# A change to a kernel

A Trainium2 kernel in raw Bass. Each change is traced through the code before it is run; then its result is given, and at the end why.

## The inputs

From the reference program:

~~~python
kernel_name = 'mk_flamingo_gated_d1_seqx_r2_0bf9e9'
~~~

The reference program's inputs, by name, type and shape:

~~~text
x: float32 [16, 256, 1024]
ctx_512: float32 [16, 256, 256]
g_xattn: float32 [1]
g_ffn: float32 [1]
L0_ffn_w_cls: float32 [64, 1024]
L0_ffn_bias: float32 [64]
L0_ffn_w_gate_up: float32 [32, 1024, 1024]
L0_ffn_w_down: float32 [32, 512, 1024]
~~~

## The kernel

This version passes the check below. Parts that the changes do not touch are left out, as marked.

~~~python
from contextlib import ExitStack
import concourse.bass as bass
from concourse import mybir
F32 = mybir.dt.float32
F16 = mybir.dt.float16
I32 = mybir.dt.int32
U32 = mybir.dt.uint32
ALU = mybir.AluOpType
ACT = mybir.ActivationFunctionType
AXX = mybir.AxisListType.X
P = 128
D = 32
G = 4
KV = 8
NH = G * KV
S = 256
T2 = S // P
H = NH * D
KB = H // P
NROUTED = 32
NALL = 64
TOPK = 8
CAP = 512
CT = CAP // P
UP_COLUMNS = {1: P, 2: 7 * P // 4, 3: 3 * P, 4: CAP}
# ... lines 26 to 30 left out
XS_SCALE = 64.0
C_SCALE = 16.0
W_SCALE = 256.0
A_SCALE = 32.0
# ... lines 35 to 40 stand in the diff
HALF = 1024
BLOCK_ORDER = (1, 2, 3, 0)
Y_BANK = (4, 0, 2, 4)
FREE = 2
Y_FREE = 8
LATE_BATCHES = 4
class Tally:
    def __init__(self, engine, sem, base=0):
        self.engine, self.sem, self.base, self.n = engine, sem, base, 0
    def add(self, instruction):
        instruction.then_inc(self.sem, 1)
        self.n += 1
        return self.base + self.n
    def wait(self, value=None):
        self.engine.wait_ge(self.sem, self.base + self.n if value is None else value)
    def close(self, steps):
        assert self.n == steps, (self.n, steps)
def gated_block_kernel(nc, x, ctx_512, g_xattn, g_ffn, w_cls, bias, w_gate_up, w_down, out, nb=16, ne=NROUTED):
    ntok = nb * S
    nq = ne + 1
    cut = nb - LATE_BATCHES
    x_v = x.rearrange("b (t p) h -> b p t h", p=P)
    c_v = ctx_512.rearrange("b (t p) h -> b p t h", p=P)
    o_v = out.rearrange("b (t p) h -> b p t h", p=P)
# ... lines 65 to 73 stand in the diff
        stack = [whole]
        def sb(name, shape, dt=F32):
            return stack[-1].enter_context(nc.sbuf_tensor(name, shape, dt))
        def sem(name):
            return whole.enter_context(nc.semaphore(name))
        psum = whole.enter_context(nc.psum_tensor("psum", [P, 8, 512], F32))
        ident = sb("ident", [P, P], F16)
        spare = sb("spare", [P, 5])
        filled = sb("filled", [1, NROUTED + 1], I32)
# ... lines 83 to 88 stand in the diff
        stack.append(first)
        x1 = sb("x1", [P, T2, H])
        xq = sb("xq", [P, T2, H])
        qf = sb("qf", [P, 2, 2, S])
        qh = sb("qh", [P, 2, 4, S], F16)
# ... lines 94 to 105 left out
        xs = sb("xs", [P, T2, 2, H], F16)
# ... lines 107 to 122 left out
        tg_ff = sb("tg_ff", [P, 1])
        bias_b = sb("bias_b", [P, NALL])
# ... lines 125 to 133 stand in the diff
        lexp = sb("lexp", [P, T2, NALL])
        lsum = sb("lsum", [P, T2])
        lrec = sb("lrec", [P, T2])
# ... lines 137 to 144 stand in the diff
        wsum = sb("wsum", [P, T2, 1])
        wzero = sb("wzero", [P, T2, 1])
        wrec = sb("wrec", [P, T2, 1])
        wfac = sb("wfac", [P, T2, 1])
        wtree = sb("wtree", [P, 2 * T2, NROUTED // 2])
        wpair = sb("wpair", [P, T2, 2])
        wroot = sb("wroot", [P, T2, 1])
        coef = sb("coef", [P, T2, NROUTED])
# ... lines 153 to 161 stand in the diff
        dest0 = sb("dest0", [P, 2, T2], I32)
        entry0 = sb("entry0", [P, 2, T2, 2], I32)
        wcraw = at[0:NALL, 0].rearrange("p h d -> p (h d)")
        wcpair = prob[0:NALL, 0, :].bitcast(F16).rearrange("p (u h) -> p u h", u=2)
# ... lines 166 to 181 stand in the diff
        ps_o = psum[:, 6, :].rearrange("p (t g d) -> p t g d", t=T2, g=G)
        X_BANK = (5, 7)
        ps_x = [psum[:, k, :] for k in X_BANK]
        ps_w16 = psum[:, 4, :].bitcast(F16)
        ps_x16 = [psum[:, k, :].bitcast(F16) for k in X_BANK]
        ps_gu = psum[:, 0:4, :].rearrange("p (r h) n -> p r h n", r=2)
        ps_g16 = [psum[:, 6, :].bitcast(F16), psum[:, 7, :].bitcast(F16)]
        ps_early16 = [psum[:, 0, :].bitcast(F16), psum[:, 1, :].bitcast(F16)]
# ... lines 190 to 195 left out
        x2_out, pairs_out = sem("x2_out"), sem("pairs_out")
        lists_set = sem("lists_set")
        lists_out = [sem("lists_out0"), sem("lists_out1")]
# ... lines 199 to 201 left out
        gathered = sem("gathered")
        first_in = [sem(f"first_in{c}") for c in range(CT)]
# ... lines 204 to 209 stand in the diff
        pool_order = sem("pool_order")
# ... lines 211 to 218 left out
        qlo_ready = sem("qlo_ready")
        khi_ready = sem("khi_ready")
        kd_ready = sem("kd_ready")
        x_full = sem("x_full")
# ... lines 223 to 233 left out
        mask_ready = sem("mask_ready")
        entry_ready = sem("entry_ready")
        list_ready = sem("list_ready")
# ... lines 237 to 244 left out
        y_full, y_free = sem("y_full"), sem("y_free")
        def on(b, lag):
            return not isinstance(b, int) or 0 <= b + lag < nb
        def at_step(b, n):
            return isinstance(b, int) and b == n
# ... lines 250 to 292 left out
        def early(b):
            return isinstance(b, int) and b >= nb
        def on_pool(b):
            return not (isinstance(b, int) and b >= nb - 3)
        def apart(b):
            return isinstance(b, int) and b >= nb - 2
        def is_first(b):
            return isinstance(b, int) and b == 0
# ... lines 301 to 309 left out
        def weights_of(e):
            return 0 if is_first(e) else e - 1
        def first_wait(eng):
            for c in range(CT):
                eng.wait_ge(first_in[c], 16)
        block = whole.enter_context(nc.Block())
        @block.sync
        def _(sp):
# ... lines 318 to 355 left out
            def maxima_rows(b, par, hf):
# ... lines 357 to 359 left out
                for part in range(2):
                    sp.dma_start(qs[96 + part:97 + part, par, hs:hs + NH // 2, :],
                                 mrow[16 * part:16 * part + 16, hf, :]).then_inc(mrow_in[hf], 16)
# ... lines 363 to 366 left out
            def store_x2(b):
                sp.wait_ge(x2_ready, b + 1)
# ... lines 369 to 375 stand in the diff
                    sp.wait_ge(x_full, of_r(b - 1, "L"))
                sp.dma_start_transpose(xt[:, t].rearrange("p a k s -> p (a k) s"),
                                       xs[:, t].rearrange("p a h -> p (a h)")).then_inc(xt_in[t], 16)
# ... lines 379 to 385 left out
            def step(b, par):
                if at_step(b, nb - 1):
                    for half_out in lists_out:
                        sp.wait_ge(half_out, 8 * T2 * TOPK * cut)
                    get_gslots(0, 0)
                    sp.dma_start(slots[:, 0], lists_v[0]).then_inc(slots_in[0], 16)
# ... lines 392 to 409 left out
                if on(b, 0):
# ... lines 411 to 416 stand in the diff
                    load_r(b)
# ... lines 418 to 442 left out
            def weights(e, i):
# ... lines 444 to 448 left out
                if i < FB:
                    for h in range(2):
                        sp.dma_start(wraw[:, i, h * HALF:(h + 1) * HALF].rearrange("p (k f) -> p k f", k=KB),
                                     gu_v[weights_of(e)][:, :, h, i * P:(i + 1) * P]).then_inc(w_in[i], 16)
                else:
                    for h in range(2):
                        sp.dma_start(wraw[:, i, h * 1024:(h + 1) * 1024].rearrange("p (k f) -> p k f", k=FB // 2),
                                     dn_v[weights_of(e)][:, 2 * h:2 * h + 2, (i - FB) * 512:(i - FB + 1) * 512]).then_inc(w_in[i], 16)
            def get_gslots(e, par):
                if isinstance(e, int) and e == 2:
                    first_wait(sp)
                elif not (isinstance(e, int) and e < 2):
                    sp.wait_ge(gathered, 16 * CT * (e - 2))
# ... lines 462 to 465 left out
            def step2(e, par, last):
# ... lines 467 to 472 stand in the diff
                    get_gslots(1, 1)
                    sp.dma_start(slots[:, 1], lists_v[1]).then_inc(slots_in[1], 16)
                    for half_out in lists_out:
                        sp.wait_ge(half_out, 8 * T2 * TOPK * nb)
# ... lines 477 to 487 left out
            sp.wait_ge(added, 16 * CT * nq)
        @block.gpsimd
        def _(pool):
            def const(ins):
                ins.then_inc(pool_order, 1)
                pool_n[0] += 1
                pool.wait_ge(pool_order, pool_n[0])
            pool_n = [0]
            const(pool.iota(empty[:], pattern=[[0, (NROUTED + 1) * CT], [0, 2]], base=int(NO_SLOT), channel_multiplier=0))
            pool.memset(ident[:], 0.0).then_inc(consts, 1)
            pool.wait_ge(consts, 1)
            const(pool.affine_select(out=ident[:], in_=ident[:], compare_op=ALU.not_equal, fill=1.0, base=0,
                                     pattern=[[-1, P]], channel_multiplier=1))
            const(pool.memset(ones[:], 1.0))
            const(pool.memset(identf[:], 0.0))
            const(pool.affine_select(out=identf[:], in_=identf[:], compare_op=ALU.not_equal, fill=1.0, base=0,
                                     pattern=[[-1, P]], channel_multiplier=1))
# ... lines 505 to 517 stand in the diff
            const(pool.memset(kd[:, :, :, 96:], 0.0))
            const(pool.memset(kd[:, :, :, 96:98], M_SCALE))
            pool.memset(half[:], -0.5).then_inc(consts, 1)
            pool.wait_ge(consts, 2)
            chain = const
# ... lines 523 to 529 left out
            def low_q(b, k):
                taken, n = q_taken(b, f"Q{k}")
                pool.wait_ge(taken, n)
                pool.tensor_tensor(ql[:, k // 2, 2 * (k % 2):2 * (k % 2) + 2], qf[:, k % 2],
                                   qh[:, k // 2, 2 * (k % 2):2 * (k % 2) + 2], ALU.subtract).then_inc(qlo_ready, 1)
            def max_pairs(b, hf):
# ... lines 536 to 538 left out
                chain(pool.tensor_scalar(mneg[:], mx[:, :, hf * 16:hf * 16 + 16], -1.0 / M_SCALE, None, ALU.mult))
                chain(pool.tensor_copy(mpair[:, hf, :, 0, :], mneg[:]))
                pool.tensor_tensor(mpair[:, hf, :, 1, :], mneg[:], mpair[:, hf, :, 0, :], ALU.subtract).then_inc(mpair_ready, 1)
            def factors(b):
# ... lines 543 to 548 stand in the diff
                for half_e in (8, 4, 2):
                    chain(pool.tensor_tensor(wtree[:, :, 0:half_e], wtree[:, :, 0:half_e], wtree[:, :, half_e:2 * half_e], ALU.add))
                chain(pool.tensor_tensor(wpair[:].rearrange("p t a -> p (t a)").unsqueeze(2), wtree[:, :, 0:1], wtree[:, :, 1:2], ALU.add))
                chain(pool.tensor_tensor(wsum[:], wpair[:, :, 0:1], wpair[:, :, 1:2], ALU.add))
                chain(pool.tensor_scalar(wsum[:], wsum[:], ROUTE_EPS, None, ALU.add))
                chain(pool.tensor_tensor(wroot[:, :, 0], wsum[:, :, 0], half[:], ALU.pow))
                chain(pool.tensor_tensor(wrec[:], wroot[:], wroot[:], ALU.mult))
                chain(pool.tensor_tensor(wzero[:], wpair[:, :, 1:2], wrec[:], ALU.mult))
# ... lines 557 to 583 stand in the diff
                pool.wait_ge(entry_ready, b + 1)
                if after is not None:
                    pool.wait_ge(v_full, after)
                for n in range(first, last):
                    pool.indirect_dma_start(
                        out=lists, out_offset=bass.IndirectOffsetOnAxis(ap=dest[:, par, n:n + 1].bitcast(U32), axis=0),
                        in_=entry[:, par, n, :], in_offset=None, bounds_check=(NROUTED + 1) * CAP - 1,
                        oob_is_err=False).then_inc(lists_out[par], 16)
            def scatter_first(b):
                pool.wait_ge(first_ready, b - nb + 3)
                for t in range(T2):
                    pool.indirect_dma_start(
                        out=lists, out_offset=bass.IndirectOffsetOnAxis(ap=dest0[:, b % 2, t:t + 1].bitcast(U32), axis=0),
                        in_=entry0[:, b % 2, t, :], in_offset=None, bounds_check=(NROUTED + 1) * CAP - 1,
                        oob_is_err=False).then_inc(first_out, 16)
# ... lines 599 to 604 stand in the diff
            def gather_rows(e, par):
# ... lines 606 to 631 stand in the diff
                    if kv == 5 and on(b, 1):
                        max_pairs(b + 1, 0)
                    if kv in Q_SLOT and on(b, 2):
                        low_q(b + 2, Q_SLOT[kv])
# ... lines 636 to 650 stand in the diff
                        scatter(b - 3, 1 - par, first, first + share[kv], 8 * b + kv - 2)
# ... lines 652 to 655 left out
            n0 = pool_n[0]
            def carry_wait(n):
# ... lines 658 to 671 stand in the diff
            def add(e, par, last):
                pool.wait_ge(slots_in[par], 8 * e + 16 if par == 0 else 8 * (e + 1))
                if not is_first(e):
                    pool.wait_ge(added, 16 * CT * e)
                for i, c in enumerate(BLOCK_ORDER):
                    pool.wait_ge(y_free, 8 * e + 2 * (i + 1) + Y_FREE)
                    carry_wait((CT + 1) * e + i + 2 - (max(0, e + 3 - nq) if isinstance(e, int) else 0))
                    pool.indirect_dma_start(
                        out=o_rows, out_offset=bass.IndirectOffsetOnAxis(ap=slots[:, par, c, 0:1].bitcast(U32), axis=0),
                        in_=ys[:, par, c, :], in_offset=None, bounds_check=ntok - 1, oob_is_err=False,
                        compute_op=ALU.add).then_inc(added, 16)
# ... lines 683 to 696 left out
        def _(act):
# ... lines 698 to 731 left out
            def q_stack(b, k):
# ... lines 733 to 738 left out
                rows = ps_x[x].rearrange("p (k s) -> p k s", k=2)
# ... lines 740 to 747 left out
            def router_exp(b):
                act.wait_ge(lneg_ready, b + 1)
                for t in range(T2):
                    act.activation(lexp[:, t], lg[:, t], ACT.Exp, bias=lneg[:, t:t + 1],
                                   scale=1.0 / (XS_SCALE * W_SCALE)).then_inc(lexp_ready, 1)
            def exps(b, kv, tt):
# ... lines 754 to 756 left out
                for pr in range(2):
                    act.wait_ge(t_full, 32 * b + 4 * kv + 2 * tt + pr + 1)
                    act.activation(prob[:, u, 512 * pr:512 * pr + 512], ps_t[:, pr], ACT.Exp,
                                   scale=1.0 / (XS_SCALE * C_SCALE * float(D) ** 0.5)).then_inc(t_free, 1)
# ... lines 761 to 766 left out
            def gu_hi(e, j, h):
# ... lines 768 to 771 left out
                act.activation(wgu[:, j, h, 0], wraw[:, j, h * HALF:(h + 1) * HALF], ACT.Copy,
                               scale=W_SCALE).then_inc(wgu_hi, 1)
            def dn_hi(e, n2):
# ... lines 775 to 777 left out
                act.activation(wdn[:, n2, 0], wraw[:, FB + n2], ACT.Copy, scale=W_SCALE).then_inc(wdn_hi, 1)
            def silu(e, j):
# ... lines 780 to 782 left out
                act.activation(sg[:, j % 2], ps_gu[:, j % 2, 0], ACT.Silu, scale=1.0 / (XS_SCALE * W_SCALE)).then_inc(sg_ready, 1)
# ... lines 784 to 789 left out
            def y_out(e, par, i, n2):
                c = BLOCK_ORDER[i]
# ... lines 792 to 799 stand in the diff
                        exps(b, kv, 0)
# ... lines 801 to 856 left out
            def take_second(u):
                c, part = u // 2, u % 2
# ... lines 859 to 906 left out
        def _(dve):
            setup = Tally(dve, dve_order)
            def link(ins, tally):
                tally.add(ins)
                tally.wait()
# ... lines 912 to 925 left out
            def carry_wait(tally):
                tally.add(dve.memset(spare[:, 0:1], 0.0))
# ... lines 928 to 930 left out
            def norm_var(which, tally):
# ... lines 932 to 936 left out
                scale = XS_SCALE ** -2
# ... lines 938 to 965 left out
            def residual(b, tally):
# ... lines 967 to 971 left out
                dve.scalar_tensor_tensor(out=x2[:].rearrange("p t h -> p (t h)"), in0=at[:].rearrange("p t h d -> p (t h d)"),
                                         scalar=tg_at[:], in1=xr[:].rearrange("p t h -> p (t h)"),
                                         op0=ALU.mult, op1=ALU.add).then_inc(x2_ready, 1)
# ... lines 975 to 977 left out
            def low_x(b, t):
                dve.wait_ge(xhi_ready, 4 * b + 2 * t + 2)
                dve.tensor_tensor(xs[:, t, 1], xn[:, t], xs[:, t, 0], ALU.subtract).then_inc(xs_ready, 1)
            def bc(ap, shape):
                return ap.to_broadcast(shape)
            def router_a(b, tally):
                x = x_bank("L", step_r(b, "L"))
                dve.wait_ge(x_full, of_r(b, "L"))
                dve.tensor_reduce(lg[:], ps_x[x][:, 0:2 * T2 * NALL].rearrange("p (t a e) -> p t e a", t=T2, a=2),
                                  AXX, ALU.add).then_inc(x_free[x], 1)
                dve.wait_ge(x_free[x], before("L", step_r(b, "L")) + 1)
                link(dve.tensor_reduce(lmax[:], lg[:], AXX, ALU.max), tally)
# ... lines 990 to 997 stand in the diff
                link(dve.tensor_tensor(biased[:], score[:], bc(bias_b[:].unsqueeze(1), [P, T2, NALL]), ALU.add), tally)
                carry_wait(tally)
                for t in range(T2):
# ... lines 1001 to 1018 stand in the diff
                tally.add(dve.tensor_reduce(wzero[:, :, 0], wsel[:, :, NROUTED:], AXX, ALU.add))
                tally.wait()
                link(dve.tensor_scalar(wsum[:], wsum[:], ROUTE_EPS, None, ALU.add), tally)
                link(dve.reciprocal(wrec[:], wsum[:]), tally)
                link(dve.tensor_tensor(wzero[:], wzero[:], wrec[:], ALU.mult), tally)
# ... lines 1024 to 1030 stand in the diff
                px = ps_x[x][:, 0:3 * NROUTED].rearrange("p (t e) -> p t e", t=3)
                link(dve.tensor_tensor(pos[:], px[:, 0:2], bc(carry[:].unsqueeze(1), [P, T2, NROUTED]), ALU.add), tally)
                dve.tensor_tensor(carry[:], px[:, 2], carry[:], ALU.add).then_inc(x_free[x], 1)
                tally.wait()
# ... lines 1035 to 1082 stand in the diff
                return orders(3) + own(3) * (b - 3)
            def gu_lo(e, j, h):
                dve.wait_ge(wgu_hi, 2 * FB * e + 2 * j + h + 1)
                dve.scalar_tensor_tensor(out=wgu[:, j, h, 1], in0=wraw[:, j, h * HALF:(h + 1) * HALF], scalar=W_SCALE,
                                         in1=wgu[:, j, h, 0], op0=ALU.mult, op1=ALU.subtract).then_inc(wgu_lo, 1)
            def dn_lo(e, n2):
                dve.wait_ge(wdn_hi, 2 * e + n2 + 1)
                dve.scalar_tensor_tensor(out=wdn[:, n2, 1], in0=wraw[:, FB + n2], scalar=W_SCALE, in1=wdn[:, n2, 0],
                                         op0=ALU.mult, op1=ALU.subtract).then_inc(wdn_lo, 1)
            def take_t(e, u):
                c, part = u // 2, u % 2
                dve.wait_ge(gt_full, 8 * e + u + 1)
                dve.tensor_copy(xgt[:, part, :, c * P:(c + 1) * P],
                                (ps_early16 if is_first(e) else ps_g16)[u % 2].rearrange("p (k t) -> p k t", k=KB)).then_inc(gt_free, 1)
            def gate_up(e, j):
# ... lines 1098 to 1102 left out
                dve.scalar_tensor_tensor(out=a32[:, j % 2], in0=ps_gu[:, j % 2, 1],
                                         scalar=A_SCALE / (XS_SCALE * W_SCALE), in1=sg[:, j % 2],
                                         op0=ALU.mult, op1=ALU.mult).then_inc(a32_ready, 1)
# ... lines 1106 to 1109 left out
            def step(b, par):
                tally = Tally(dve, dve_order, orders(b))
                def scored(kv, t):
                    if kv == 0 and on(b, 0):
                        maxima(b, KV - 1, t)
                    if kv > 0 and on(b, 1):
# ... lines 1116 to 1124 stand in the diff
                        stats_x(b - 1, 0, tally)
                    if kv == 4 and on(b, 2):
# ... lines 1127 to 1143 left out
                        gate_up(0, 2)
                    if kv == 7 and on(b, -2):
# ... lines 1146 to 1151 stand in the diff
                    if kv < 3 and on(b, -1):
                        heads_out(b - 1, kv + KV - 3, tally)
# ... lines 1154 to 1157 left out
                        norm_var(0, tally)
                    if kv == 1 and on(b, 2):
                        norm_shift(0, nth_norm1(b + 2))
                    if kv == 1 and at_step(b, nb - 2):
                        dve.wait_ge(x_full, of_q(nb - 1, "Q3"))
                        dve.memset(xg[:], 0.0).then_inc(xg_clear, 1)
                    if kv == 5 and at_step(b, -2):
                        constants()
                        router_rows()
                    if kv == 1 and at_step(b, nb):
# ... lines 1168 to 1236 left out
        def _(pe):
            pe.wait_ge(consts, 2)
            def router_rows():
                pe.wait_ge(setup_act, 2)
                pe.wait_ge(setup_dve, 3)
                for u in range(2):
                    if u:
                        pe.wait_ge(setup_dve, 4)
                    for k in range(KB):
                        mm = pe.transpose(ps_w16[:, k * NALL:(k + 1) * NALL], wcpair[:, u, k * P:(k + 1) * P], ident[0:NALL, 0:NALL])
# ... lines 1247 to 1262 left out
            def m_transpose(b, hf):
                pe.wait_ge(mpair_ready, 2 * b + hf + 1)
                px = take_bank(f"M{hf}", step_p(b, f"M{hf}"))
                for t in range(T2):
                    mm = pe.transpose(px[0:32, t * P:(t + 1) * P], mpair[:, hf, t].rearrange("p a h -> p (a h)"), ident[:])
                mm.then_inc(x_full, 1)
            def scores(b, par, kv, t):
# ... lines 1270 to 1273 left out
                for pr in range(2):
# ... lines 1275 to 1277 left out
                    for i in range(2):
                        h = head(kv, 2 * pr + i)
                        mm = pe.matmul(ps_s[:, pr, i * S:(i + 1) * S], qs[0:96, par, h, t * P:(t + 1) * P],
# ... lines 1281 to 1292 left out
            def values(b, par, kv, u):
# ... lines 1294 to 1300 left out
                for tt in range(2):
                    for i in range(2):
                        g = 2 * u + i
                        mm = pe.matmul(ps_v[VW * i:VW * (i + 1), u, :], vf[:, par, tt, kv, :],
# ... lines 1305 to 1307 left out
            def o_transpose(b, kv):
# ... lines 1309 to 1312 left out
                for t in range(T2):
                    for u in range(G // 2):
                        mm = pe.transpose(ps_o[:, t, 2 * u:2 * u + 2, :].rearrange("p g d -> p (g d)"),
                                          ot[:, kv % 2, u, t * P:(t + 1) * P], identf[:])
                mm.then_inc(o_full, 1)
            def logits(b):
                take_bank("L", b + 2)
                px = ps_x[x_bank("L", b + 2)]
                for t in range(T2):
                    pe.wait_ge(xt_in[t], 16 * (b + 1))
                    for part in range(2):
                        for k in range(KB):
                            mm = pe.matmul(px[:, t * 2 * NALL:(t + 1) * 2 * NALL], xt[:, t, part, k, :],
# ... lines 1326 to 1339 left out
            def t_rows(e, u, skipped=0):
                c, part = u // 2, u % 2
# ... lines 1342 to 1345 left out
                elif u == 0:
# ... lines 1347 to 1353 stand in the diff
                    if kv == 0 and on(b, 0):
# ... lines 1355 to 1397 left out
            def up_half(n, s, w, nt, h):
                pe.wait_ge(wgu_lo, 2 * n + h + 1)
                for k in range(KB):
                    for a, c in TERMS:
                        mm = pe.matmul(ps_gu[:, s, h, 0:UP_COLUMNS[nt]], w[:, a, k, :], xgt[:, c, k, 0:UP_COLUMNS[nt]],
# ... lines 1403 to 1421 left out
            def down_part(c, n2, k):
                i = BLOCK_ORDER.index(c)
                w = wdn[:, n2].rearrange("p a (k h) -> p a k h", k=FB)
                for a, o in ((0, 0), (1, 0), (0, 1)):
                    mm = pe.matmul(psum[:, Y_BANK[i] + n2, :], apair[:, o, k, c * P:(c + 1) * P], w[:, a, k, :],
# ... lines 1427 to 1524 left out
~~~

## The check

Each version is built for the chip and then run in the instruction-level simulator with its race detector on. The run must end, and the outputs must be finite and agree with the reference within bounds. A version can fail by a data race, a semaphore race, a deadlock, NaN or inf, wrong values, a read of memory that it has not written, or a refusal by the build. The simulator fills memory that was never written with NaN and refuses most reads of bytes that still belong to an earlier tile.

## Change 1, to the kernel above

~~~diff
--- before.py
+++ after.py
@@ -35,6 +35,7 @@
 M_SCALE = 32768.0
 VW = 2 * D
 NO_SLOT = float(1 << 20)
+XW = 2 * H + 2 * NROUTED
 FILLS = ["M1", "Q0", "L", "Q1", "M0", "Q2", "C", "Q3"]
 Q_SLOT = {3: 0, 4: 1, 6: 2}
 CHUNKS = FB + 2
@@ -65,9 +66,10 @@
     o_rows = out.rearrange("b s h -> (b s) h")
     gu_v = w_gate_up.rearrange("e (k p) (h f) -> e p k h f", p=P, h=2)
     dn_v = w_down.rearrange("e (k p) h -> e p k h", p=P)
-    pairs = nc.dram_tensor("pairs", [ntok, 2 * H], F16).ap()
+    pairs = nc.dram_tensor("pairs", [ntok, XW // 2], I32).ap()
     lists = nc.dram_tensor("lists", [(NROUTED + 1) * CAP, 2], I32).ap()
-    pairs_v = pairs.rearrange("(b t p) h -> b p t h", p=P, t=T2)
+    pairs_v = pairs[:, 0:H].rearrange("(b t p) h -> b p t h", p=P, t=T2)
+    coefs_v = pairs[:, H:XW // 2].rearrange("(b t p) h -> b p t h", p=P, t=T2)
     lists_v = lists.rearrange("(e c p) w -> e p c w", p=P, c=CT)
     lists_all = lists.rearrange("(p a) w -> p (a w)", p=P)
     with ExitStack() as whole:
@@ -83,6 +85,7 @@
         before_cut = sb("before_cut", [1, 1])
         nothing = sb("nothing", [P, 1])
         xgt = sb("xgt", [P, 2, KB, CAP], F16)
+        cexp = sb("cexp", [P, 2, CT, 1])
         gslots = sb("gslots", [P, 2, CT, 2], I32)
         slots = sb("slots", [P, 2, CT, 2], I32)
         first = ExitStack()
@@ -125,9 +128,7 @@
         identf = sb("identf", [P, P])
         tri = sb("tri", [P, P], F16)
         ones = sb("ones", [P, P], F16)
-        iota_e = sb("iota_e", [P, NROUTED])
         slot0 = sb("slot0", [P, NROUTED])
-        token = sb("token", [P, T2, TOPK])
         lg = sb("lg", [P, T2, NALL])
         lmax = sb("lmax", [P, T2])
         lneg = sb("lneg", [P, T2])
@@ -137,8 +138,6 @@
         score = sb("score", [P, T2, NALL])
         biased = sb("biased", [P, T2, NALL])
         top = sb("top", [P, T2, TOPK])
-        topi = sb("topi", [P, T2, TOPK], U32)
-        topf = sb("topf", [P, T2, TOPK])
         left = sb("left", [P, T2, NALL])
         mask = sb("mask", [P, T2, NALL], F16)
         wsel = sb("wsel", [P, T2, NALL])
@@ -153,9 +152,8 @@
         pos = sb("pos", [P, T2, NROUTED])
         place = sb("place", [P, T2, NROUTED])
         carry = sb("carry", [P, NROUTED])
-        hot = sb("hot", [P, T2, TOPK, NROUTED])
-        pick = sb("pick", [P, 2, T2, TOPK, NROUTED])
-        picked = sb("picked", [P, 2, T2 * TOPK])
+        key = sb("key", [P, T2, NROUTED])
+        keyed = sb("keyed", [P, 2, T2, TOPK])
         dest = sb("dest", [P, 2, T2 * TOPK], I32)
         entry = sb("entry", [P, 2, T2 * TOPK, 2], I32)
         spot0 = sb("spot0", [P, 2, T2])
@@ -166,16 +164,17 @@
         empty = sb("empty", [P, (NROUTED + 1) * CT, 2], I32)
         stack.pop()
         first.close()
-        xg = sb("xg", [P, CT, 2, H], F16)
+        xg = sb("xg", [P, CT, XW], F16)
         wraw = sb("wraw", [P, CHUNKS, 2048])
         wgu = sb("wgu", [P, FB, 2, 2, HALF], F16)
         sg = sb("sg", [P, 2, CAP])
         a32 = sb("a32", [P, 2, CAP])
-        sb("gap_a", [P, 512])
+        sb("gap_a", [P, 384])
         apair = sb("apair", [P, 2, FB, CAP], F16)
         sb("gap_b", [P, 1024])
         wdn = sb("wdn", [P, 2, 2, 2048], F16)
         ys = sb("ys", [P, 2, CT, H])
+        xgc = xg[:, :, 2 * H:XW].bitcast(F32)
         ps_s = psum[:, 0:2, :]
         ps_t = psum[:, 2:4, :]
         ps_v = psum[:, 4, :].rearrange("p (u s) -> p u s", u=G // 2)
@@ -204,6 +203,7 @@
         filled_set = sem("filled_set")
         xg_clear = sem("xg_clear")
         none_set = sem("none_set")
+        coef_ready, coefs_out, coef_set = sem("coef_ready"), sem("coefs_out"), sem("coef_set")
         added = sem("added")
         consts = sem("consts")
         dve_order = sem("dve_order")
@@ -369,7 +369,10 @@
                 sp.dma_start(o_v[b], x2[:]).then_inc(x2_out, 16)
             def store_pairs(b):
                 sp.wait_ge(xs_ready, 2 * b + 2)
-                sp.dma_start(pairs_v[b], xs[:].rearrange("p t a h -> p t (a h)")).then_inc(pairs_out, 16)
+                sp.dma_start(pairs_v[b], xs[:].rearrange("p t a h -> p t (a h)").bitcast(I32)).then_inc(pairs_out, 16)
+            def store_coefs(b):
+                sp.wait_ge(coef_ready, b + 1)
+                sp.dma_start(coefs_v[b], coef[:].bitcast(I32)).then_inc(coefs_out, 16)
             def turn_x(b, t):
                 sp.wait_ge(xs_ready, 2 * b + t + 1)
                 if b > 0 and t == 0:
@@ -411,6 +414,8 @@
                     maxima_rows(b, par, 1)
                 if on(b, -1):
                     store_x2(b - 1)
+                if on(b, -3) and b <= nb:
+                    store_coefs(b - 3)
                 if on(b, 1) and not at_step(b, -1):
                     load_v(b + 1, 1 - par)
                 if on(b, 0):
@@ -467,6 +472,8 @@
                 if is_first(e):
                     for i in range(CHUNKS):
                         weights(1, i)
+                        if i in (1, 2):
+                            store_coefs(nb - 3 + i)
                     for half_out in lists_out:
                         sp.wait_ge(half_out, 8 * T2 * TOPK * (nb - 2))
                     sp.wait_ge(first_out, 2 * 16 * T2)
@@ -505,13 +512,12 @@
             const(pool.memset(vf[:, :, :, :, D:], 1.0))
             const(pool.affine_select(out=tri[:], in_=ones[:], compare_op=ALU.is_gt, fill=0.0, base=0,
                                      pattern=[[1, P]], channel_multiplier=-1))
-            const(pool.iota(iota_e[:], pattern=[[1, NROUTED]], base=0, channel_multiplier=0,
-                            allow_small_or_imprecise_dtypes=True))
+            const(pool.memset(entry[:], 0))
+            const(pool.memset(entry0[:], 0))
+            const(pool.iota(entry0[:, :, :, 0], pattern=[[S, 2], [P, T2]], base=(nb - 2) * S, channel_multiplier=1))
             const(pool.iota(slot0[:], pattern=[[CAP, NROUTED]], base=CAP - int(NO_SLOT), channel_multiplier=0,
                             allow_small_or_imprecise_dtypes=True))
             const(pool.memset(slot0[:, 0:1], -NO_SLOT))
-            const(pool.iota(token[:], pattern=[[P, T2], [0, TOPK]], base=0, channel_multiplier=1,
-                            allow_small_or_imprecise_dtypes=True))
             const(pool.memset(half[:], -0.5))
             const(pool.memset(spare[:, 3:4], 0.0))
             const(pool.memset(carry[:], 0.0))
@@ -543,6 +549,8 @@
                 pool.wait_ge(mask_ready, b + 1)
                 if b == 0:
                     pool.wait_ge(setup_dve, 2)
+                else:
+                    pool.wait_ge(coefs_out, 16 * b)
                 chain(pool.tensor_tensor(wsel[:], score[:], mask[:], ALU.mult))
                 parts = wsel[:].rearrange("p t (a e) -> p (t a) e", a=2)
                 chain(pool.tensor_tensor(wtree[:], parts[:, :, 0:16], parts[:, :, 16:32], ALU.add))
@@ -557,27 +565,14 @@
                 chain(pool.tensor_scalar(wzero[:], wzero[:], ROUTE_SCALE, 1.0, ALU.mult, ALU.add))
                 chain(pool.tensor_tensor(wfac[:], wzero[:], wrec[:], ALU.mult))
                 chain(pool.tensor_tensor(wfac[:, :, 0], wfac[:, :, 0], tg_ff[:].to_broadcast([P, T2]), ALU.mult))
-                chain(pool.tensor_tensor(coef[:], wsel[:, :, 0:NROUTED], wfac[:].to_broadcast([P, T2, NROUTED]), ALU.mult))
-            def picks(b, part):
-                sums = pick[:].rearrange("p w t k e -> p (w t k) e")
-                picked_t = picked[:].rearrange("p w n -> p (w n)").unsqueeze(2)
-                if part == 0:
-                    pool.wait_ge(list_ready, b + 1)
-                    for w, src in ((0, place), (1, coef)):
-                        chain(pool.tensor_tensor(pick[:, w], hot[:], src[:].unsqueeze(2).to_broadcast([P, T2, TOPK, NROUTED]),
-                                                 ALU.mult))
-                    return
-                for half_e in (16, 8, 4, 2):
-                    chain(pool.tensor_tensor(sums[:, :, 0:half_e], sums[:, :, 0:half_e], sums[:, :, half_e:2 * half_e], ALU.add))
-                chain(pool.tensor_tensor(picked_t, sums[:, :, 0:1], sums[:, :, 1:2], ALU.add))
+                pool.tensor_tensor(coef[:], wsel[:, :, 0:NROUTED], wfac[:].to_broadcast([P, T2, NROUTED]), ALU.mult).then_inc(coef_ready, 1)
+                pool.wait_ge(coef_ready, b + 1)
             def entries(b, par):
+                pool.wait_ge(list_ready, T2 * (b + 1))
                 if b > 1:
                     pool.wait_ge(lists_out[par], 8 * T2 * TOPK * (b - par))
-                pool.tensor_scalar(dest[:, par], picked[:, 0], NO_SLOT, None, ALU.add).then_inc(pool_order, 1)
-                pool.tensor_copy(entry[:, par, :, 1].bitcast(F32), picked[:, 1]).then_inc(pool_order, 1)
-                pool_n[0] += 2
-                chain(pool.tensor_copy(entry[:, par, :, 0], token[:].rearrange("p t k -> p (t k)")))
-                pool.tensor_scalar(token[:], token[:], float(S), None, ALU.add).then_inc(entry_ready, 1)
+                chain(pool.tensor_scalar(dest[:, par], keyed[:, par].rearrange("p t k -> p (t k)"), -1.0, NO_SLOT, ALU.mult, ALU.add))
+                pool.iota(entry[:, par, :, 0], pattern=[[P, T2], [0, TOPK]], base=b * S, channel_multiplier=1).then_inc(entry_ready, 1)
             def scatter(b, par, first, last, after=None):
                 if b == 0 and first == 0:
                     pool.wait_ge(lists_set, 16)
@@ -599,6 +594,7 @@
             def gather_first():
                 pool.wait_ge(gslots_in[0], 16)
                 pool.wait_ge(pairs_out, 16 * cut)
+                pool.wait_ge(coefs_out, 16 * cut)
                 pool.wait_ge(xg_clear, 1)
                 chain(pool.tensor_tensor(spare[:, 2:3], spare[:, 3:4], spare[:, 3:4], ALU.mult))
                 gather_rows(0, 0)
@@ -606,26 +602,30 @@
                 rows = cut * S if is_first(e) else ntok
                 for c in range(CT):
                     pool.indirect_dma_start(
-                        out=xg[:, c].rearrange("p a h -> p (a h)"), out_offset=None, in_=pairs[0:rows],
+                        out=xg[:, c].bitcast(I32), out_offset=None, in_=pairs[0:rows],
                         in_offset=bass.IndirectOffsetOnAxis(ap=gslots[:, par, c, 0:1].bitcast(U32), axis=0),
                         bounds_check=rows - 1, oob_is_err=False).then_inc(first_in[c] if is_first(e) else gathered, 16)
+            def keep(e, par):
+                if is_first(e):
+                    first_wait(pool)
+                else:
+                    pool.wait_ge(gathered, 16 * CT * e)
+                if not (isinstance(e, int) and e < 2):
+                    pool.wait_ge(y_free, 8 * (e - 1) + Y_FREE)
+                pool.tensor_copy(cexp[:, par], xgc[:, :, bass.ds(weights_of(e), 1)]).then_inc(coef_set, 1)
             SHARE = (0, 0, 3, 3, 2, 3, 1, 2)
             LATE = (0, 0, 3, 3, 3, 3, 4, 0)
             def step(b, par):
                 for kv in range(KV):
-                    if kv == 0 and on(b, -3) and not early(b):
-                        picks(b - 3, 0)
                     if kv == 0 and on(b, 2):
                         norm1(b + 2)
                     if kv == 0 and on(b, 0):
                         max_pairs(b, 1)
-                    if kv == 0 and on(b, -3) and not early(b):
-                        picks(b - 3, 1)
                     if kv == 1 and at_step(b, nb - 1):
                         gather_first()
                     elif kv == 1 and on(b, -4) and not early(b):
                         scatter(b - 4, par, 14, 16, 8 * b + kv - 2)
-                    if kv == 1 and on(b, -3) and not early(b):
+                    if kv == 1 and on(b, -3) and (not early(b) or at_step(b, nb)):
                         entries(b - 3, 1 - par)
                     if kv == (3 if early(b) or at_step(b, nb - 1) else 4) and on(b, -1):
                         norm2(b - 1)
@@ -636,15 +636,19 @@
                     if kv == 6 and on(b, -2) and on_pool(b - 2):
                         factors(b - 2)
                     if at_step(b, nb):
+                        if kv == 2:
+                            keep(0, 0)
                         if kv in (2, 3):
                             scatter(b - 3, 1 - par, 9 * (kv - 2), 9 if kv == 2 else T2 * TOPK)
                     elif at_step(b, nb + 1):
                         if kv == 3:
                             scatter_first(b - 3)
+                            entries(b - 3, 1 - par)
                             scatter(b - 3, 1 - par, 0, 12)
                     elif early(b):
                         if kv == 3:
                             scatter_first(b - 3)
+                            entries(b - 3, 1 - par)
                     elif kv >= 2 and on(b, -3):
                         share = LATE if at_step(b, nb - 1) or at_step(b, nb - 2) else SHARE
                         first = sum(share[:kv])
@@ -658,14 +662,20 @@
                 pool.wait_ge(pool_order, n0 + n)
                 pool.tensor_tensor(spare[:, 2:3], spare[:, 3:4], spare[:, 3:4], ALU.mult).then_inc(pool_order, 1)
             pool.wait_ge(pairs_out, 16 * nb)
+            pool.wait_ge(coefs_out, 16 * nb)
             pool.wait_ge(x2_out, 16 * nb)
             def gather(e, par):
                 pool.wait_ge(gslots_in[par], 8 * e + 16 if par == 0 else 8 * (e + 1))
                 pool.wait_ge(gt_full, 8 * e)
+                if not (isinstance(e, int) and e == 1):
+                    keep(e - 1, 1 - par)
+                pool.wait_ge(coef_set, e)
                 carry_wait(0 if isinstance(e, int) and e == 1 else (CT + 1) * (e - 2) + 1)
                 gather_rows(e, par)
             def gather_none():
                 pool.wait_ge(gt_full, 8 * nq)
+                keep(nq - 1, (nq - 1) % 2)
+                pool.wait_ge(coef_set, nq)
                 pool.iota(gslots[:, nq % 2], pattern=[[0, CT], [0, 2]], base=int(NO_SLOT), channel_multiplier=0).then_inc(none_set, 1)
                 pool.wait_ge(none_set, 1)
                 gather_rows(nq, nq % 2)
@@ -792,8 +802,10 @@
                 act.wait_ge(y_full, 8 * e + 2 * i + n2 + 1)
                 if not (isinstance(e, int) and e < 2) and i == 0 and n2 == 0:
                     act.wait_ge(added, 16 * CT * (e - 1))
+                if i == 0 and n2 == 0:
+                    act.wait_ge(coef_set, e + 1)
                 act.activation(ys[:, par, c, n2 * 512:(n2 + 1) * 512], psum[:, Y_BANK[i] + n2, :], ACT.Copy,
-                               scale=slots[:, par, c, 1:2].bitcast(F32)).then_inc(y_free, 1)
+                               scale=cexp[:, par, c]).then_inc(y_free, 1)
             def step(b, par):
                 for kv in range(KV):
                     if on(b, 0):
@@ -990,8 +1002,8 @@
                 dve.tensor_scalar(lneg[:], lmax[:], -1.0 / (XS_SCALE * W_SCALE), None, ALU.mult).then_inc(lneg_ready, 1)
             def router_b(b, tally):
                 dve.wait_ge(lexp_ready, 2 * b + 2)
-                if not is_first(b):
-                    dve.wait_ge(entry_ready, b)
+                if not is_first(b) and on_pool(b - 1):
+                    dve.wait_ge(coef_ready, b)
                 link(dve.tensor_reduce(lsum[:], lexp[:], AXX, ALU.add), tally)
                 link(dve.reciprocal(lrec[:], lsum[:]), tally)
                 link(dve.tensor_tensor(score[:], lexp[:], bc(lrec[:].unsqueeze(2), [P, T2, NALL]), ALU.mult), tally)
@@ -1001,18 +1013,17 @@
                     tally.add(dve.max(top[:, t], biased[:, t]))
                 tally.wait()
             def router_i(b, tally):
-                if not is_first(b):
-                    dve.wait_ge(entry_ready, b)
+                if not is_first(b) and on_pool(b - 1):
+                    dve.wait_ge(coef_ready, b)
                 tally.wait()
                 carry_wait(tally)
                 for t in range(T2):
-                    tally.add(dve.max_index(topi[:, t], top[:, t], biased[:, t]))
                     tally.add(dve.match_replace(left[:, t], top[:, t], biased[:, t], -1e30))
                 tally.wait()
                 dve.tensor_tensor(mask[:], left[:], biased[:], ALU.not_equal).then_inc(mask_ready, 1)
-                tally.add(dve.tensor_copy(topf[:], topi[:]))
             def router_w(b, tally):
                 dve.wait_ge(mask_ready, b + 1)
+                dve.wait_ge(coefs_out, 16 * b)
                 tally.wait()
                 link(dve.tensor_tensor(wsel[:], score[:], mask[:], ALU.mult), tally)
                 tally.add(dve.tensor_reduce(wsum[:, :, 0], wsel[:], AXX, ALU.add))
@@ -1024,7 +1035,8 @@
                 link(dve.tensor_scalar(wzero[:], wzero[:], ROUTE_SCALE, 1.0, ALU.mult, ALU.add), tally)
                 link(dve.scalar_tensor_tensor(out=wfac[:, :, 0], in0=wzero[:, :, 0], scalar=tg_ff[:], in1=wrec[:, :, 0],
                                               op0=ALU.mult, op1=ALU.mult), tally)
-                link(dve.tensor_tensor(coef[:], wsel[:, :, 0:NROUTED], bc(wfac[:], [P, T2, NROUTED]), ALU.mult), tally)
+                dve.tensor_tensor(coef[:], wsel[:, :, 0:NROUTED], bc(wfac[:], [P, T2, NROUTED]), ALU.mult).then_inc(coef_ready, 1)
+                dve.wait_ge(coef_ready, b + 1)
             def positions(b, tally):
                 x = x_bank("C", step_r(b, "C"))
                 dve.wait_ge(x_full, of_r(b, "C"))
@@ -1035,48 +1047,33 @@
                 link(dve.tensor_tensor(place[:], pos[:], bc(slot0[:].unsqueeze(1), [P, T2, NROUTED]), ALU.add), tally)
                 link(dve.scalar_tensor_tensor(out=place[:], in0=pos[:], scalar=float(CAP), in1=place[:],
                                               op0=ALU.is_lt, op1=ALU.mult), tally)
-                dve.tensor_tensor(hot[:].rearrange("p t k e -> p (t k) e"),
-                                  bc(iota_e[:].unsqueeze(1), [P, T2 * TOPK, NROUTED]),
-                                  bc(topf[:].rearrange("p t k -> p (t k)").unsqueeze(2), [P, T2 * TOPK, NROUTED]),
-                                  ALU.is_equal).then_inc(list_ready, 1)
                 if isinstance(b, int) and b == cut - 1:
                     dve.wait_ge(x_free[x], before("C", step_r(b, "C")) + 1)
                     tally.add(dve.tensor_scalar(slot0[:, 0:1], carry[:, 0:1], -1.0, float(CAP) - NO_SLOT, ALU.mult, ALU.add))
                     link(dve.tensor_scalar(before_cut[:], carry[0:1, 0:1], float(CAP), None, ALU.min), tally)
             def first_entries(b, tally):
-                dve.wait_ge(list_ready, b + 1)
-                tally.wait()
+                dve.wait_ge(mask_ready, b + 1)
                 link(dve.tensor_tensor(spot0[:, b % 2], place[:, :, 0], mask[:, :, 0], ALU.mult), tally)
-                tally.add(dve.tensor_scalar(dest0[:, b % 2], spot0[:, b % 2], NO_SLOT, None, ALU.add))
-                tally.add(dve.tensor_copy(entry0[:, b % 2, :, 1].bitcast(F32), coef[:, :, 0]))
-                link(dve.tensor_copy(entry0[:, b % 2, :, 0], token[:, :, 0]), tally)
+                link(dve.tensor_scalar(dest0[:, b % 2], spot0[:, b % 2], NO_SLOT, None, ALU.add), tally)
                 dve.memset(place[:, :, 0:1], 0.0).then_inc(first_ready, 1)
-            def entries_a(b, tally):
-                dve.wait_ge(list_ready, b + 1)
+            def keys(b, par, tally):
+                dve.wait_ge(mask_ready, b + 1)
                 if apart(b):
                     dve.wait_ge(first_ready, b - nb + 3)
-                if not on_pool(b - 1):
-                    tally.wait()
-                else:
-                    dve.wait_ge(entry_ready, b)
-                for w, src in ((0, place), (1, coef)):
-                    for t in range(T2):
-                        tally.add(dve.tensor_tensor(pick[:, w, t], hot[:, t], bc(src[:, t].unsqueeze(1), [P, TOPK, NROUTED]), ALU.mult))
-            def entries_b(b, par, tally):
-                tally.wait()
-                link(dve.tensor_reduce(picked[:], pick[:].rearrange("p w t k e -> p w (t k) e"), AXX, ALU.add), tally)
+                if not is_first(b):
+                    dve.wait_ge(list_ready, T2 * b)
                 if not (isinstance(b, int) and b < 2):
-                    dve.wait_ge(lists_out[par], 8 * T2 * TOPK * (b - par))
-                tally.add(dve.tensor_scalar(dest[:, par], picked[:, 0], NO_SLOT, None, ALU.add))
-                tally.add(dve.tensor_copy(entry[:, par, :, 1].bitcast(F32), picked[:, 1]))
-                link(dve.tensor_copy(entry[:, par, :, 0], token[:].rearrange("p t k -> p (t k)")), tally)
-                dve.tensor_scalar(token[:], token[:], float(S), None, ALU.add).then_inc(entry_ready, 1)
-                dve.wait_ge(entry_ready, b + 1)
-            N_A, N_OUT, N_R1, N_R2, N_W, N_R3 = 7, 1, 7, 26, 9, 8
+                    dve.wait_ge(entry_ready, b - 1)
+                link(dve.scalar_tensor_tensor(out=key[:], in0=place[:], scalar=-1.0, in1=mask[:, :, 0:NROUTED],
+                                              op0=ALU.mult, op1=ALU.mult), tally)
+                carry_wait(tally)
+                for t in range(T2):
+                    dve.max(keyed[:, par, t], key[:, t]).then_inc(list_ready, 1)
+            N_A, N_OUT, N_R1, N_R2, N_W = 7, 1, 7, 24, 8
             def own(b):
                 return (N_A * on(b, 2) + N_OUT * (3 * on(b, -1) + 5 * on(b, 0))
-                        + N_R1 * on(b, -1) + (N_R2 - N_W * on_pool(b - 2)) * on(b, -2) + N_R3 * (on(b, -3) and early(b))
-                        + 4 * (on(b, -2) and apart(b - 2)) + 2 * at_step(b, cut + 1))
+                        + N_R1 * on(b, -1) + (N_R2 - N_W * on_pool(b - 2)) * on(b, -2)
+                        + 2 * (on(b, -2) and apart(b - 2)) + 2 * at_step(b, cut + 1))
             def orders(b):
                 if isinstance(b, int):
                     return sum(own(i) for i in range(-2, b))
@@ -1116,9 +1113,6 @@
                         maxima(b + 1, kv - 1, t)
                 for kv in range(KV):
                     scored(kv, 0)
-                    if kv == 0 and early(b) and on(b, -3):
-                        entries_a(b - 3, tally)
-                        entries_b(b - 3, 1 - par, tally)
                     if kv == 0 and on(b, 2):
                         stats_q(b + 2, 0, tally)
                     if kv == 3 and on(b, -1):
@@ -1146,6 +1140,7 @@
                         positions(b - 2, tally)
                         if apart(b - 2):
                             first_entries(b - 2, tally)
+                        keys(b - 2, par, tally)
                     if kv == 7 and at_step(b, nb + 1):
                         act_lo(0, 2)
                     scored(kv, 1)
@@ -1347,7 +1342,7 @@
                     pe.wait_ge(gathered, 16 * CT * e)
                 pe.wait_ge(gt_free, 8 * e + u - 1 + FREE)
                 for k in range(KB):
-                    mm = pe.transpose((ps_early16 if is_first(e) else ps_g16)[u % 2][:, k * P:(k + 1) * P], xg[:, c, part, k * P:(k + 1) * P], ident[:])
+                    mm = pe.transpose((ps_early16 if is_first(e) else ps_g16)[u % 2][:, k * P:(k + 1) * P], xg[:, c, part * H + k * P:part * H + (k + 1) * P], ident[:])
                 mm.then_inc(gt_full, 1 + 2 * skipped)
             def step(b, par):
                 def scored(kv, t):
~~~

### Trace

1. Hunks in order.
- XW = 2112. `pairs` becomes I32 rows of 1056 words, with views `pairs_v` (1024 words) and `coefs_v` (32 words).
- Permanent `cexp`. Removed: `iota_e`, `token`, `topi`, `topf`, `hot`, `pick`, `picked`. Added: `key`, `keyed`.
- `xg` is [P, CT, XW], `gap_a` shrinks by 128 words, and `xgc` is an fp32 view.
- Semaphores `coef_ready`, `coefs_out`, `coef_set`.
- SP: `store_pairs` bitcast, `store_coefs` in `step` and in `step2`.
- Pool: setup memsets and iota, `factors` waits, `entries` by iota, `keep`, `gather` and `gather_none` waits, moved `entries`.
- ACT: `y_out` scale from `cexp`.
- DVE: `router_b/i/w` waits, `first_entries`, `keys`, tally constants.
- PE: flat indexing of `xg`.

2. Row layout. H = 1024, so xs holds 2048 fp16 = 1024 I32 words, and the coefficients fill words 1024..1055. `xg[:, c].bitcast(I32)` has 1056 words, matching `pairs[0:rows]`. `xgc` takes fp16 columns 2048..2112, which is 32 fp32. PE reads `part * H + k * P`, the old bytes. Shapes agree.

3. Does the key route equal the old picks? A chosen expert has place = pos + slot - NO_SLOT, negative. `key = -place*mask` is therefore NO_SLOT - slot, positive; unchosen or overflowing experts give 0. At most 8 of 64 are chosen, so `dve.max` returns every positive value. `dest = -keyed + NO_SLOT` restores the slot, and 0 gives NO_SLOT, above the bounds check, so it is dropped. All values stay below 2^24, exact in fp32. Each entry of a token holds the same token number, so order among the 8 is free.

4. Token numbers. `base=b * S`, `[[P, T2], [0, TOPK]]`, channel 1 give b*256 + t*128 + p for flat n = t*8 + k. `entry0` has base (nb-2)*S and step S over `b % 2`; with nb = 16, batch 14 uses index 0 and 15 uses index 1. Right. `b` may be a loop value in steady steps, so the iota base may be an expression. Whether iota takes that, or a 2-D pattern for a 1-D strided output, is not settled by the printed lines; this stays a build risk.

5. `b <= nb` and `if b == 0 ... else` would also meet a loop value, if the steps of SP and Pool have one. `if b > 1` in `entries` and `b > 0` in `turn_x` already use comparisons there. If `b == 0` were truthy for a loop value, the new `coefs_out` wait would vanish; the representation is not visible.

6. Tally counts. `router_w` now has wsel, two reductions, eps, reciprocal, product, scale, wfac: 8 = N_W. N_R2: 26 - 1 (coef) - 2 (max_index) - 1 (topf) + 2 (link and `carry_wait` in `keys`) = 24. `first_entries` has 2 links, matching `2 * (...)`. The old eight of N_R3 (4+1+3) leave with entries_a/b. Counts agree.

7. Were needed waits lost? Pool's `factors(b-1)` reads score and mask; `router_b`, `router_i` wait `coef_ready, b`, incremented by its last operation. `place` is now read only by DVE, and `keys` links its read. `keyed[par]` of batch b-2 was read by `entries(b-2)`: `wait_ge(entry_ready, b - 1)` covers exactly that. `key` is guarded by `list_ready, T2 * b`. `dest` and `entry` are guarded by `lists_out[par]`, for b = 2: 128*2 = 256 = 16 scatters.

8. Late steps, nb = 16. `keys(13)` at step 15 precedes `entries(13)` at Pool step 16, kv 1. `keys(14)` at step 16 needs entry_ready 13, from `entries(12)` at step 15. `keys(15)` at step 17 needs 14, from step 16 kv 1. `entries(14)` runs at step 17 kv 3, `entries(15)` at step 18. No cycle.

9. Coefficient stores. SP step b stores b-3, through 13 at step 16; `step2(0)` stores 14 and 15 after weights(1,1) and (1,2). `factors(b-2)` at kv 6 waits 16*(b-2), the stores through b-3. `router_w(15)` at step 17 waits 240, which includes batch 14, so SP must pass weights(1,0) and (1,1). Their waits are left out; that early chunks are consumed by then is likely, but the print does not show it. Writing coef b waits for store b-1, so only one such DMA is in flight on `coefs_out`, and a wait cannot be met by mixed increments.

10. Does the larger `xg` hit live data? x1 + xq take 16384 bytes; xg is 16896, so 512 bytes of qf[:,0] are covered. The clear runs at step nb-2, kv 1, after x_full for Q3 of nb-1. Q3 uses qf[:,1]. Q2's qf[:,0] is read by Pool `low_q` at step nb-3, kv 6. `scored(1,0)` of DVE follows PE scores behind the M1 fill, which waits `mpair_ready`, sent by Pool at kv 0 of nb-2, after `low_q`. That appears to order it, though fill placement is partly left out.

11. wraw through a32 shift 512 bytes, and `gap_a` gives 512 back, so apair, wdn and ys keep their addresses. The late router buffers move down about 6 KiB. Their overlap with apair, wdn or ys cannot be formed from the print. Total space shrinks in the first phase; the second phase is unchanged.

12. `keep`. `keep(0,0)` waits `first_in`; `gather(e)` calls `keep(e-1)` and waits `coef_set, e` before overwriting xg. cexp[par] reuse waits y_free 8*(e-1)+8, which is the outputs of experts 0..e-2. Deadlock with `y_out(e)`, which waits coef_set e+1? The carry numbers give the Pool order gather(1), gather(2), add(0), gather(3), add(1): keep(e) comes before add(e), and its y_free demand is older. Index e-1 gives 31 for e = 32. No cycle.

13. Legality. Pool `tensor_copy` touches SBUF only. ACT scale is a [P,1] fp32 pointer in SBUF, which the Trainium skill's ScalarE page allows. Unused rows of xg are zero after `memset(xg[:])` or keep what an earlier gather left there, so `cexp` is finite; their adds are out of bounds and dropped.

14. Weighing: the counts, values and handshakes close. The riskiest new access is xg's 512 bytes over qf, ordered by the `mpair_ready` chain. The remaining risks are iota with a loop-valued base and moved late buffers under the overlay. The forecast is a pass, with moderate confidence.

Verdict before the run: it passes the check (chance of passing: 62 in 100).

### Result

The version failed with a data race.

~~~text
RaceCondition: Single-core race (core 0)
WRITE(xg) without proper synchronization with prior op READ(qf) which is Pool instruction #561, but this WRITE is only synchronized with Pool instructions through #557.
Prior Instruction I-2808 :  PL TensorTensor wait:S[x_free1]>=58 out=[dt.float16@ql_set+1024:[[2048, 128], [1, 512]]] in=[dt.float32@qf_set:[[1024, 128], [1, 512]], dt.float16@qh_set+1024:[[2048, 128], [1, 512]]] op=AluOpType.subtract  update:S[qlo_ready]++1
Current Instruction I-7228 : DVE Memset wait:S[x_full]>=117 out=[dt.uint32@xg_set:[[4224, 128], [1, 4224]]] mode=Const constant=0  update:S[xg_clear]++1
~~~

## Trying a fix

The message puts the DVE `memset(xg[:], 0.0)`, waiting `x_full` at 117, against Pool instruction 561, whose wait is `x_free1` at 58. That read is `low_q(nb - 1, 2)`: its `qh` offset 1024 means k = 2, and it reads `qf[:, 0]`. The memset is ordered only through Pool instruction 557. `x1` and `xq` take 16384 bytes; `XW` makes `xg` 16896, so its last 512 bytes lie on `qf`. Step 10 saw this overlap but trusted a chain that does not cover it. A repair must order the read or remove the overlap. A wait on `qlo_ready` would need a count that rests on left-out increments. A 512-byte pad before `qf` keeps `xg` off it. Restoring `gap_a` to 512 words restores the old offsets of the second-phase buffers against `qf` and its followers.

~~~diff
--- before.py
+++ after.py
@@ -93,4 +93,5 @@
         x1 = sb("x1", [P, T2, H])
         xq = sb("xq", [P, T2, H])
+        sb("gap_x", [P, XW // 2 - H + NROUTED * 3])
         qf = sb("qf", [P, 2, 2, S])
         qh = sb("qh", [P, 2, 4, S], F16)
@@ -170,5 +171,5 @@
         sg = sb("sg", [P, 2, CAP])
         a32 = sb("a32", [P, 2, CAP])
-        sb("gap_a", [P, 384])
+        sb("gap_a", [P, 512])
         apair = sb("apair", [P, 2, FB, CAP], F16)
         sb("gap_b", [P, 1024])
~~~

`xg` now ends where `qf` starts, so the memset covers only `x1`, `xq` and the pad, as its old wait allowed. From `qf` up to the first removed router buffer, every overlap with `wraw` through `ys` is as in the passing version. The first phase gained about 6 KiB from the removed buffers and spends 512 bytes; the second grows by 512 bytes and likely fits. Router buffers moved closer under `apair`, `wdn` or `ys` remain the main risk, beside a handshake fault still hidden. Chance of passing: 66 in 100.

The patched version passed the check.

The pass confirms that keeping `xg` off `qf` removes the race; it does not test the `gap_a` hunk alone, and the patched version was not run on a chip. The pad cures the fault without a new wait. It costs 512 bytes in the first phase, and the larger `gap_a` costs 512 bytes in the second. The cause's "against `qf` and its followers" holds only up to where `iota_e` stood; later buffers moved. A DVE wait on `low_q`'s completion before the clear would be another place.

## Why change 1 failed

The rule: a write may reuse bytes only when it is ordered after the completion of every earlier read or write of them on another engine or by a DMA. The Trainium skill's architecture page says that engines synchronise only through semaphores. In the passing kernel the clear ended where `qf` begins, so its one wait on a PE fill did not have to cover Pool's subtraction. On a chip the zeros could land before Pool's read and spoil `ql`. That is a real hazard, not run.

The trace in hindsight. Step 10 found the exact bytes, clear and reader, then closed the suspicion wrongly: "`scored(1,0)` of DVE follows PE scores behind the M1 fill, which waits `mpair_ready`". It took for granted that those scores follow the M1 transpose of step nb-2, an order no printed line gives, and the result refutes it.

Counting Pool's queue in step nb-3 gives a likely reading. `max_pairs(b + 1, 0)` at kv 5 ends at #557, `SHARE[5]` adds three scatters, and `low_q` at kv 6 is #561. DVE then knew only the earlier `mpair_ready`.

The printed code gave the warning: `low_q` signals `qlo_ready`, which the clear never waits for, while `x_full` counts PE fills. Step 14 named this the riskiest access and still rested a pass on the unseen chain.

The layout and tally counts of steps 2 and 6 stand. In step 11 `gap_a` does give the 512 bytes back, but the step missed the permanent `cexp`, 2 × 4 × 1 × 4 = 32 bytes allocated below both overlays. So `apair`, `wdn` and `ys` keep their places only relative to `x1`, and the second phase of the failing version grows by those 32 bytes; this has no part in the fault. The patched version moves these three 512 bytes further up, together with `qf`.

To carry over. When a tile that overlays released buffers grows, list every engine and DMA that still reads or writes the newly covered bytes. Then either find or add a wait that orders the new write after that access's completion, directly or through a chain of semaphores, or move the buffer out from under the tile and recheck every later overlap. A semaphore that says a PSUM bank was filled does not show that work on the previous contents' SBUF copy is finished.
